# A change to a kernel

A Trainium2 kernel in raw Bass. Each change is traced through the code before it is run; then its result is given, and at the end why.

## The inputs

The reference program's inputs, by name, type and shape:

~~~text
x: float32 [8, 512, 256]
cond_1024: float32 [8, 256]
L0_cond_router_w: float32 [8, 256]
L0_cond_router_t_w: float32 [8, 256]
L0_cond_router_bias: float32 [8]
L0_cond_sw1: float32 [512, 256]
L0_cond_sw3: float32 [512, 256]
L0_cond_sw2: float32 [256, 512]
L0_cond_rw1: float32 [8, 128, 256]
L0_cond_rw2: float32 [8, 256, 128]
L1_cond_W1: float32 [256, 256]
L1_cond_b1: float32 [256]
L1_cond_W2: float32 [256, 256]
L1_cond_b2: float32 [256]
L2_cond_base_up: float32 [256, 256]
L2_cond_base_down: float32 [256, 256]
L2_cond_ln_gamma: float32 [256]
L2_cond_ln_beta: float32 [256]
L2_cond_W1: float32 [256, 256]
L2_cond_bias1: float32 [256]
L2_cond_W2: float32 [256, 8192]
L2_cond_bias2: float32 [8192]
L3_cond_Wxz: float32 [256, 256]
L3_cond_bxz: float32 [256]
L3_cond_Whz: float32 [256, 256]
L3_cond_bhz: float32 [256]
L3_cond_Wxr: float32 [256, 256]
L3_cond_bxr: float32 [256]
L3_cond_Whr: float32 [256, 256]
L3_cond_bhr: float32 [256]
L3_cond_Wxh: float32 [256, 256]
L3_cond_bxh: float32 [256]
L3_cond_Whh: float32 [256, 256]
L3_cond_bhh: float32 [256]
L3_cond_Whq: float32 [256, 256]
L3_cond_bhq: float32 [256]
~~~

## The kernel

This version passes the check below. Parts that the changes do not touch are left out, as marked.

~~~python
from contextlib import ExitStack
import numpy as np
import concourse.bass as bass
from concourse import mybir
ALU = mybir.AluOpType
ACT = mybir.ActivationFunctionType
F32 = mybir.dt.float32
BF16 = mybir.dt.bfloat16
F16 = mybir.dt.float16
U32 = mybir.dt.uint32
AX_X = mybir.AxisListType.X
AX_XY = mybir.AxisListType.XY
P = 128
B, T, D = 8, 512, 256
KC = D // P
TOK = P
STEPS = TOK // B
BLOCKS = T // STEPS
HS = 512
EXPERTS, HR = 8, 128
RANK = 8
BR = B * RANK
ADAPT = 4 * RANK * D
XPARTS = 3
HPARTS = 2
W_TOP, S_TOP = 14, 12
GATE_OPS = 13
Z, R, H = range(3)
EPS_GATE, EPS_LN = 1e-9, 1e-5
LEAST_PEAK = 2.0 ** -40
EXPONENT_BITS = 0x7F800000
def count(m, per, extra=0):
    return m[0] * (2 * per) + ((m[1] + 1) * per + extra)
def pair_count(m, per):
    return m[0] * per + (m[1] // 2 + 1) * per
def step_count(m, s):
    return m[0] * (2 * STEPS) + (m[1] * STEPS + s + 1)
def token_start(m):
    return m[0] * (2 * TOK) + m[1] * TOK
def build(nc, a, out):
    with ExitStack() as ctx:
        def sb(name, shape, dt=F32):
            return ctx.enter_context(nc.sbuf_tensor(name, shape, dt))
        def ps(name, shape=(P, 512), dt=F32):
            return ctx.enter_context(nc.psum_tensor(name, list(shape), dt))
        def sem(name):
            return ctx.enter_context(nc.semaphore(name))
        sw1 = sb("sw1", [P, KC, HS])
        sw3 = sb("sw3", [P, KC, HS])
# ... lines 50 to 53 left out
        rtw = sb("rtw", [P, KC, EXPERTS])
        rbias = sb("rbias", [P, EXPERTS])
        l1w1 = sb("l1w1", [P, KC, D])
        l1w2 = sb("l1w2", [P, KC, D])
# ... lines 58 to 61 left out
        aw2 = sb("aw2", [P, KC, ADAPT])
        lnab = sb("lnab", [P, 3, KC])
        abias = sb("abias", [BR, 4, D])
        wx = sb("wx", [P, 3, KC, D])
        wh = sb("wh", [P, 3, KC, D])
        wrest = sb("wrest", [P, 3, KC, D])
        whp = sb("whp", [P, HPARTS, 3, KC, D], F16)
# ... lines 69 to 72 left out
        bq = sb("bq", [P, KC])
        ident = sb("ident", [P, P])
        iota = sb("iota", [P, EXPERTS])
        own = sb("own", [BR, TOK])
# ... lines 77 to 87 left out
        cn = sb("cn", [B, D])
        cT = sb("cT", [P, KC, B])
        ah = sb("ah", [P, KC, B])
        wrow = sb("wrow", [B, ADAPT])
        low = sb("low", [BR, 4, D])
        a2b1 = sb("a2b1", [P, 2, KC, BR])
        xt = sb("xt", [P, 2, KC, TOK])
        holder = sb("holder", [P, 1])
        score = sb("score", [P, EXPERTS])
# ... lines 97 to 114 left out
        ge = sb("ge", [P, 2, 4 * TOK])
# ... lines 116 to 118 left out
        um = sb("um", [BR, TOK])
        vm = sb("vm", [BR, TOK])
        x3 = sb("x3", [P, 2, KC, TOK])
        bx = whp[0:XPARTS, 1].rearrange("p g k d -> p (g k d)").bitcast(F32).rearrange("p (g d) -> p g d", g=3)
        bh = low[0:XPARTS, 0:3]
        bpart = ge[0:XPARTS].rearrange("p u c -> p (u c)").bitcast(BF16)[:, 0:2 * 3 * D]\
            .rearrange("p (u g d) -> p u g d", u=2, g=3)
        hist = aw2[:, 1, 0:2 * KC * TOK].rearrange("p (u k t) -> p u k t", u=2, k=KC)
        state = sb("state", [P, KC, HPARTS, B], F16)
        rh = sb("rh", [P, KC, B])
        rhp = sb("rhp", [P, KC, HPARTS, B], F16)
# ... lines 130 to 149 left out
        def before(par, s):
            return (par, s - 1) if s else (1 - par, STEPS - 1)
        gate_rh = [ps(f"gate_rh{i}") for i in range(2)]
        gate_z = [ps(f"gate_z{i}") for i in range(2)]
        rh_ps = [t[:, :].rearrange("p (g k t) -> p g k t", g=2, k=KC) for t in gate_rh]
        z_ps = [t[:, :].rearrange("p (a k t) -> p a k t", a=HPARTS, k=KC) for t in gate_z]
        A1, A3, E47, E5 = (ps(f"bank{i}") for i in range(4))
        spare = (gate_rh[0], gate_z[0], gate_rh[1])
        y_ps = E47[:, 0:KC * TOK].rearrange("p (k t) -> p k t", k=KC)
        score_ps = E47[:, KC * TOK:KC * TOK + EXPERTS]
        l0_ps = E5[:, 0:KC * TOK].rearrange("p (k t) -> p k t", k=KC)
        mid_ps = E5[:, 0:KC * TOK].rearrange("p (k t) -> p k t", k=KC)
        low_ps = E5[0:BR, KC * TOK:(KC + 1) * TOK]
        cond_in, l1_in, ad_in, ad2_in, l0_in, l0r_in, l2_in, rec_in, const_in, wx_in = (
            sem(n) for n in ("cond_in", "l1_in", "ad_in", "ad2_in", "l0_in", "l0r_in", "l2_in", "rec_in",
                             "const_in", "wx_in"))
        abias_in, bias_in, wq_in, wx_scaled, setup_pool, peaks_dve, peaks_pe, scales_done = (
            sem(n) for n in ("abias_in", "bias_in", "wq_in", "wx_scaled", "setup_pool", "peaks_dve", "peaks_pe", "scales_done"))
        x_in = [sem("x_in0"), sem("x_in1")]
        stored = sem("stored")
        low_in = sem("low_in")
        split_w, setup_pe, setup_act, setup_dve, wrow_dve, adapt_pe, lowT_pe, ready_dve = (
            sem(n) for n in ("split_w", "setup_pe", "setup_act", "setup_dve", "wrow_dve", "adapt_pe", "lowT_pe",
                             "ready_dve"))
        names = ("scores_done", "a1_done", "a3_done", "ex47_done", "ex03_done", "cb47_done", "cb03_done", "l0_done",
                 "u_done", "mid_done", "v_done", "l2_done", "y_done",
# ... lines 176 to 186 left out
        def blocks(eng, body):
            body((0, 0), 0, False, True, True)
            with eng.Fori(0, (BLOCKS - 4) // 2) as j:
                body((j, 1), 1, True, True, True)
                body((j, 2), 0, True, True, True)
            body((0, BLOCKS - 3), 1, True, True, True)
            body((0, BLOCKS - 2), 0, True, True, False)
            body((0, BLOCKS - 1), 1, True, False, False)
        def later(m, d):
            return (m[0], m[1] + d)
        @block.sync
        def _(sp):
            sp.dma_start(cond_tok[:], a["cond_tok"]).then_inc(cond_in, 16)
            sp.dma_start(cond[:], a["cond"]).then_inc(cond_in, 16)
            sp.dma_start(rw[:], a["rw"]).then_inc(l0_in, 16)
            sp.dma_start(rtw[:], a["rtw"]).then_inc(l0_in, 16)
            sp.dma_start(sw1[:], a["sw1"]).then_inc(l0_in, 16)
            sp.dma_start(aw1[:], a["aw1"]).then_inc(ad_in, 16)
            sp.dma_start(lnab[:], a["lnab"]).then_inc(ad_in, 16)
            sp.dma_start(sw3[:], a["sw3"]).then_inc(l0_in, 16)
            sp.dma_start(rw1[:], a["rw1"]).then_inc(l0r_in, 16)
            sp.dma_start(sw2[:], a["sw2"]).then_inc(l0r_in, 16)
            sp.dma_start(rw2[:], a["rw2"]).then_inc(l0r_in, 16)
            for k in range(KC):
                sp.dma_start(aw2[:, k], a["aw2"][:, k], max_dma_last_dim=8192).then_inc(ad2_in, 16)
            sp.dma_start(down[:], a["down"]).then_inc(l2_in, 16)
            sp.dma_start(up[:], a["up"]).then_inc(l2_in, 16)
            for g in range(3):
                sp.dma_start(wx[:, g], a["wx"][g]).then_inc(wx_in, 16)
            sp.dma_start(wq[:], a["wq"]).then_inc(wq_in, 16)
            for i in range(4):
                sp.wait_ge(wrow_dve, 4 * (i + 1))
                for b in range(B):
                    src = wrow[b:b + 1, i * RANK * D:(i + 1) * RANK * D].rearrange("b (r d) -> b r d", r=RANK)
                    sp.dma_start(low[b * RANK:(b + 1) * RANK, i, :], src).then_inc(low_in, 16)
        @block.gpsimd
        def _(pool):
            pool.dma_start(xt[:, 0], a["xT"][:, :, 0:TOK]).then_inc(x_in[0], 16)
            pool.dma_start(ident[:], a["ident"]).then_inc(const_in, 16)
            pool.dma_start(iota[:], a["iota"]).then_inc(const_in, 16)
            pool.dma_start(own[:], a["own"]).then_inc(const_in, 16)
            pool.dma_start(rbias[:], a["rbias"].partition_broadcast(P)).then_inc(const_in, 16)
            pool.dma_start(xt[:, 1], a["xT"][:, :, TOK:2 * TOK]).then_inc(x_in[1], 16)
            for g in range(3):
                pool.dma_start(wh[:, g], a["wh"][g]).then_inc(rec_in, 16)
            pool.dma_start(l1w1[:], a["l1w1"]).then_inc(l1_in, 16)
            pool.dma_start(l1w2[:], a["l1w2"]).then_inc(l1_in, 16)
            pool.dma_start(l1b[:], a["l1b"]).then_inc(l1_in, 16)
            pool.dma_start(bx, a["bx"].partition_broadcast(XPARTS)).then_inc(bias_in, 16)
            pool.dma_start(bh, a["bh"].partition_broadcast(XPARTS)).then_inc(bias_in, 16)
            pool.dma_start(bq[:], a["bq"]).then_inc(bias_in, 16)
            for b in range(B):
                pool.dma_start(abias[b * RANK:(b + 1) * RANK], a["abias"]).then_inc(abias_in, 16)
            pool.wait_ge(setup_dve, 3)
            pool.tensor_tensor(lnv[:, 2:3], lnv[:, 0:1], lnv[:, 1:2], ALU.pow).then_inc(setup_pool, 1)
            def exp_scores(m):
                pool.wait_ge(score_in, count(m, 1))
                pool.tensor_tensor(expn[:], euler[:], score[:], ALU.pow).then_inc(score_exp, 1)
            pool.memset(euler[:], float(np.e)).then_inc(setup_pool, 1)
            pool.wait_ge(setup_pool, 2)
            exp_scores((0, 0))
            pool.wait_ge(scales_done, 1)
            for g in range(3):
                pool.tensor_scalar(wrest[:, g], wh[:, g], wscale[:, g:g + 1], None, ALU.mult).then_inc(split_w, 1)
            pool.wait_ge(split_w, 3)
            pool.tensor_copy(whp[:, 0], wrest[:]).then_inc(split_w, 1)
            pool.wait_ge(split_w, 4)
            pool.wait_ge(scales_done, 1 + 3 * XPARTS)
            pool.tensor_tensor(whp[:, 1], wrest[:], whp[:, 0], ALU.subtract).then_inc(split_w, 1)
            pool.wait_ge(wq_in, 16)
            pool.tensor_scalar(wqh[:], wq[:], qscale[:], None, ALU.mult).then_inc(split_w, 1)
            def xcols(m):
                at = token_start(m)
                return at if type(at) is int else pool.snap(at)
            def load_x(at, par):
                pool.dma_start(xt[:, par], a["xT"][:, :, bass.ds(at, TOK)]).then_inc(x_in[par], 16)
            def store(m):
                at = xcols(m)
                pool.wait_ge(out_done, count(m, 1))
                pool.dma_start(out[:, :, bass.ds(at, TOK)], osb[:]).then_inc(stored, 16)
            pool.wait_ge(wx_in, 16 * 3)
            for g in range(3):
                pool.tensor_scalar(wx[:, g], wx[:, g], xscale[:, g:g + 1], None, ALU.mult).then_inc(wx_scaled, 1)
            pool.wait_ge(x1_done, 1)
            load_x(2 * TOK, 0)
# ... lines 272 to 285 left out
        def _(pe):
            def mm(o, w, x, start, stop):
                return pe.matmul(o, w, x, start=start, stop=stop, skip_group_check=True)
            def scores(m, par):
                pe.wait_ge(x_in[par], pair_count(m, 16))
                for k in range(KC):
                    i = mm(score_ps, xt[:, par, k], rw[:, k], k == 0, k == KC - 1)
                i.then_inc(scores_done, 1)
            def up_chunks(ps_, w, par, chunks, done, last):
                for c in chunks:
                    for k in range(KC):
                        i = mm(ps_[:, c % 4 * TOK:(c % 4 + 1) * TOK], w[:, k, c * P:(c + 1) * P], xt[:, par, k],
                               k == 0, k == KC - 1)
                if last:
                    i.then_inc(done, 1)
# ... lines 301 to 307 left out
            def l0_out(half, kind, chunks, start=False, done=None):
                for c in chunks:
                    w = sw2 if kind == "s" else rw2
                    g = gs[:, c * TOK:(c + 1) * TOK] if kind == "s" else ge[:, c // 4, c % 4 * TOK:(c % 4 + 1) * TOK]
                    i = mm(l0_ps[:, half], w[:, c, half * P:(half + 1) * P], g, start and c == chunks[0], False)
                if done is not None:
                    i.then_inc(done, 1)
            def mid_base(m):
                pe.wait_ge(x2_done, count(m, 1))
                for half in range(KC):
                    for k in range(KC):
                        mm(mid_ps[:, half], down[:, k, half * P:(half + 1) * P], x2[:, k],
                           half == 0 and k == 0, False)
            def low_in_rank(w, x, done):
                for k in range(KC):
                    i = mm(low_ps, a2b1[:, w, k], x[:, k], False, k == KC - 1)
                i.then_inc(done, 1)
            def mid_low(m):
                pe.wait_ge(um_done, count(m, 1))
                for half in range(KC):
                    i = mm(mid_ps[:, half], low[:, 3, half * P:(half + 1) * P], um[:], False, True)
                i.then_inc(mid_done, 1)
            def up_base(m):
                pe.wait_ge(g2_done, count(m, 1))
                for half in range(KC):
                    for k in range(KC):
                        mm(mid_ps[:, half], up[:, k, half * P:(half + 1) * P], g2[:, k], half == 0 and k == 0, False)
            def up_low(m):
                pe.wait_ge(vm_done, count(m, 1))
                for half in range(KC):
                    i = mm(mid_ps[:, half], low[:, 0, half * P:(half + 1) * P], vm[:], False, True)
                i.then_inc(l2_done, 1)
            def project(par, g, half):
                o = z_ps[par][:, 0, half] if g == Z else rh_ps[par][:, g - 1, half]
                mm(o, brow[:, g, half * P:(half + 1) * P], ones_row[:], g != H and half == 0, False)
                for k in range(KC):
                    mm(o, wx[:, g, k, half * P:(half + 1) * P], x3[:, par, k], False, False)
            def y_out(m, par):
                pe.wait_ge(st_all, step_count(m, STEPS - 1) + 1)
                for half in range(KC):
                    for k in range(KC):
                        i = mm(y_ps[:, half], wqh[:, k, half * P:(half + 1) * P], hist[:, par, k], k == 0, k == KC - 1)
                i.then_inc(y_done, 1)
            def recur(p_, g, wpart, view, part, last=None):
                for half in range(KC):
                    for k in range(KC):
# ... lines 354 to 372 left out
            def step_end(m, par, s):
                n = step_count(m, s)
                ph = rh_ps[par][:, 1, :, s * B:(s + 1) * B]
                pe.wait_ge(rh_hi, n)
                recur(ph, H, 0, rhp, 0)
                recur(ph, H, 1, rhp, 0)
                pe.wait_ge(rh_low, n)
                recur(ph, H, 0, rhp, 1, h_done)
# ... lines 381 to 418 left out
            def between_steps(m, par, s, has_y, has_l23, has_l0):
                m1, m2 = later(m, 1), later(m, 2)
                q = 1 - par
                if has_l23:
# ... lines 423 to 426 left out
                    if s == 6:
                        pe.wait_ge(x3_done, count(m1, 1))
                        project(q, R, 0)
                        project(q, R, 1)
# ... lines 431 to 465 left out
            def body(m, par, has_y, has_l23, has_l0):
                for s in range(STEPS):
                    step(m, par, s)
                    between_z_h(m, par, s, has_y, has_l23, has_l0)
                    step_end(m, par, s)
                    between_steps(m, par, s, has_y, has_l23, has_l0)
            pe.wait_ge(cond_in, 32)
            pe.wait_ge(l0_in, 64)
            for k in range(KC):
                i = mm(A1[:, 0:EXPERTS], cond_tok[:, k], rtw[:, k], k == 0, k == KC - 1)
            i.then_inc(setup_pe, 1)
            pe.wait_ge(l1_in, 48)
            for half in range(KC):
                for k in range(KC):
                    i = mm(A3[:, half * B:(half + 1) * B], l1w1[:, k, half * P:(half + 1) * P], condT[:, k],
                           k == 0, k == KC - 1)
            i.then_inc(setup_pe, 1)
            pe.wait_ge(const_in, 64)
            pe.wait_ge(ready_dve, 1)
            for k in range(KC):
                i = mm(E47[:, k * B:(k + 1) * B], cn[:, k * P:(k + 1) * P], ident[0:B, 0:B], True, True)
            i.then_inc(setup_pe, 1)
            pe.wait_ge(ready_dve, 2)
            for half in range(KC):
                for k in range(KC):
                    i = mm(gate_rh[1][:, half * B:(half + 1) * B], l1w2[:, k, half * P:(half + 1) * P], l1h[:, k],
                           k == 0, k == KC - 1)
            i.then_inc(setup_pe, 1)
            pe.wait_ge(ad_in, 32)
            pe.wait_ge(ready_dve, 3)
            for half in range(KC):
                for k in range(KC):
                    i = mm(E5[:, half * B:(half + 1) * B], aw1[:, k, half * P:(half + 1) * P], cT[:, k],
                           k == 0, k == KC - 1)
            i.then_inc(setup_pe, 1)
            def l0_whole_a(m, par):
                scores(m, par)
                up_chunks(A1, sw1, par, range(4), a1_done, True)
                up_chunks(A3, sw3, par, range(4), a3_done, True)
                pe.wait_ge(l0r_in, 48)
                pe.wait_ge(score_in, count(m, 1))
                up_chunks(E47, rw1, par, range(4, 8), ex47_done, True)
                pe.wait_ge(sa_done, count(m, 1))
                up_chunks(A1, rw1, par, range(0, 4), ex03_done, True)
            def l0_whole_b(m, par):
                pe.wait_ge(pe47_done, count(m, 1))
                spread_gates(m, E47, (4, 5, 6, 7), cb47_done, True)
                pe.wait_ge(gs_done, count(m, 1))
                spread_gates(m, A3, (0, 1, 2, 3), cb03_done, True)
                l0_out(0, "s", (0, 1, 2, 3), start=True)
                l0_out(1, "s", (0, 1, 2, 3))
                pe.wait_ge(ge47_done, count(m, 1))
                l0_out(0, "r", (4, 5, 6, 7))
                l0_out(1, "r", (4, 5, 6, 7))
                pe.wait_ge(ge03_done, count(m, 1))
                l0_out(0, "r", (0, 1, 2, 3))
                l0_out(1, "r", (0, 1, 2, 3), done=l0_done)
            pe.wait_ge(setup_dve, 10)
            l0_whole_a((0, 0), 0)
            pe.wait_ge(peaks_dve, 5)
            mm(gate_rh[0][0:4, 0:P], peak[:], ident[:], True, True).then_inc(peaks_pe, 1)
            pe.wait_ge(peaks_dve, 7)
            mm(gate_z[0][:, 0:4], ones4[:], peakd[:], True, True).then_inc(peaks_pe, 1)
            pe.wait_ge(scales_done, 1)
            pe.wait_ge(ad2_in, 32)
            pe.wait_ge(setup_act, 2)
            for c in range(ADAPT // 512):
                if c >= 3:
                    pe.wait_ge(wrow_dve, c - 2)
                p_ = spare[c % 3]
                for k in range(KC):
                    i = mm(p_[0:B, :], ah[:, k], aw2[:, k, c * 512:(c + 1) * 512], k == 0, k == KC - 1)
                i.then_inc(adapt_pe, 1)
            l0_whole_b((0, 0), 0)
            pe.wait_ge(ready_dve, 4)
            for i_, src in enumerate((2, 1)):
                for k in range(KC):
                    i = mm(gate_rh[0][:, (i_ * KC + k) * BR:(i_ * KC + k + 1) * BR], low[:, src, k * P:(k + 1) * P],
                           ident[0:BR, 0:BR], True, True)
            i.then_inc(lowT_pe, 1)
            pe.wait_ge(ready_dve, 5)
            m0 = (0, 0)
            pe.wait_ge(l2_in, 32)
            mid_base(m0)
            low_in_rank(0, x2, u_done)
            l0_whole_a((0, 1), 1)
            mid_low(m0)
            up_base(m0)
            low_in_rank(1, g2, v_done)
            up_low(m0)
            pe.wait_ge(x3_done, 1)
            pe.wait_ge(wx_scaled, 3)
            pe.wait_ge(scales_done, 1 + 3 * XPARTS)
            for g in (R, Z, H):
                for half in range(KC):
                    project(0, g, half)
# ... lines 562 to 566 left out
        def _(act):
            def func(o, i, f, **kw):
                return act.activation(o, i, f, **kw)
            def tanh_a1(m):
                act.wait_ge(a1_done, count(m, 1))
                func(sig1[:], A1[:, :], ACT.Tanh, scale=0.5).then_inc(a1_sig, 1)
            def gelu_experts(m, group, p_, ready, done):
                act.wait_ge(ready, count(m, 1))
                func(pe_e[:, group], p_[:, :], ACT.Gelu).then_inc(done, 1)
            def gelu_mid(m):
                act.wait_ge(mid_done, count(m, 1))
                func(g2[:], mid_ps, ACT.Gelu).then_inc(g2_done, 1)
            def after(m, par, s, has_y, has_l23, has_l0):
                m1, m2 = later(m, 1), later(m, 2)
                q = 1 - par
                if has_l23:
                    if s == 2:
                        gelu_mid(m1)
                if has_l0:
                    if s == 5:
                        tanh_a1(m2)
                    if s == 9:
                        gelu_experts(m2, 1, E47, ex47_done, pe47_done)
                    if s == 11:
                        gelu_experts(m2, 0, A1, ex03_done, pe03_done)
            tanh_scale = [act.alloc_register(f"tanh_scale{g}") for g in range(3)]
            def body(m, par, has_y, has_l23, has_l0):
                for s in range(STEPS):
                    n = step_count(m, s)
                    now = slice(s * B, (s + 1) * B)
                    act.wait_ge(r_done, n)
                    func(rg[:], rh_ps[par][:, 0, :, now], ACT.Tanh, scale=tanh_scale[R]).then_inc(rg_done, 1)
                    act.wait_ge(zsum_done, n)
                    func(zg[:], zsum[:], ACT.Tanh, scale=tanh_scale[Z]).then_inc(zg_done, 1)
                    act.wait_ge(h_done, n)
                    func(ht[:], rh_ps[par][:, 1, :, now], ACT.Tanh, scale=tanh_scale[H]).then_inc(ht_done, 1)
                    after(m, par, s, has_y, has_l23, has_l0)
            act.wait_ge(setup_dve, 6)
            func(l1sig[:], l1pre[:], ACT.Tanh, scale=0.5).then_inc(setup_act, 1)
            act.wait_ge(setup_pe, 5)
            for half in range(KC):
                i = func(ah[:, half], E5[:, half * B:(half + 1) * B], ACT.Gelu, bias=lnab[:, 2, half:half + 1])
            i.then_inc(setup_act, 1)
            act.wait_ge(setup_dve, 8)
            func(l1sig[:], l1pre[:], ACT.Tanh, scale=0.5).then_inc(setup_act, 1)
            m0, m1 = (0, 0), (0, 1)
            tanh_a1(m0)
            gelu_experts(m0, 1, E47, ex47_done, pe47_done)
            gelu_experts(m0, 0, A1, ex03_done, pe03_done)
            tanh_a1(m1)
            gelu_mid(m0)
            gelu_experts(m1, 1, E47, ex47_done, pe47_done)
            gelu_experts(m1, 0, A1, ex03_done, pe03_done)
            act.wait_ge(scales_done, 1)
            for g in (Z, R, H):
                act.reg_load(tanh_scale[g], unscale[0:1, g:g + 1].bitcast(U32))
            blocks(act, body)
        @block.vector
        def _(dve):
            def add_router_bias(m):
                dve.wait_ge(scores_done, count(m, 1))
                dve.scalar_tensor_tensor(score[:], score_ps, -1.0, tbias[:], ALU.mult, ALU.subtract)\
                   .then_inc(score_in, 1)
# ... lines 630 to 665 left out
            def silu_a1(m):
                dve.wait_ge(a1_sig, count(m, 1))
                dve.scalar_tensor_tensor(sa[:], sig1[:], 1.0, A1[:, :], ALU.add, ALU.mult).then_inc(sa_done, 1)
            def times_a3(m):
                dve.wait_ge(a3_done, count(m, 1))
                dve.wait_ge(sa_done, count(m, 1))
                dve.tensor_tensor(gs[:], sa[:], A3[:, :], ALU.mult).then_inc(gs_done, 1)
            def times_gate(m, group, p_, ready, mine, done):
                dve.wait_ge(ready, count(m, 1))
                dve.wait_ge(mine, count(m, 1))
                dve.tensor_tensor(ge[:, group], pe_e[:, group], p_[:, :], ALU.mult).then_inc(done, 1)
            def finish_l0(m, par):
                dve.wait_ge(l0_done, count(m, 1))
                dve.scalar_tensor_tensor(x1[:], l0_ps, 1.0 / 6.0, xt[:, par], ALU.mult, ALU.add).then_inc(x1_done, 1)
            def l1(m):
                dve.wait_ge(x1_done, count(m, 1))
                g = gate2[:].unsqueeze(2).to_broadcast([P, KC, STEPS, B])
                dve.tensor_tensor(x2[:].rearrange("p k (t b) -> p k t b", b=B),
                                  x1[:].rearrange("p k (t b) -> p k t b", b=B), g, ALU.mult).then_inc(x2_done, 1)
            def keep_own(m, dst, ready, done):
                dve.wait_ge(ready, count(m, 1))
                dve.tensor_tensor(dst[:], own[:], low_ps, ALU.mult).then_inc(done, 1)
            def finish_l2(m, par):
                dve.wait_ge(l2_done, count(m, 1))
                dve.scalar_tensor_tensor(x3[:, par], x2[:], 2.0, mid_ps, ALU.mult, ALU.add).then_inc(x3_done, 1)
            def y_add(m, par):
                dve.wait_ge(y_done, count(m, 1))
                if not (type(m[0]) is int and m[1] == 0):
                    dve.wait_ge(stored, count(m, 16, -16))
                for half in range(KC):
                    i = dve.scalar_tensor_tensor(osb[:, half], y_ps[:, half], bq[:, half:half + 1], x3[:, par, half],
                                                 ALU.add, ALU.add)
                i.then_inc(out_done, 1)
# ... lines 699 to 741 left out
            def body(m, par, has_y, has_l23, has_l0):
                for s in range(STEPS):
# ... lines 744 to 748 left out
                    dve.wait_ge(rg_done, n)
                    dve.scalar_tensor_tensor(rhp[:, :, 0], rg[:], 1.0, old, ALU.add, ALU.mult).then_inc(rh_hi, 1)
                    dve.scalar_tensor_tensor(rh[:], rg[:], 1.0, old, ALU.add, ALU.mult).then_inc(rh_all, 1)
                    z_now = z_ps[par][:, :, :, s * B:(s + 1) * B]
                    dve.wait_ge(z_done, n)
                    dve.tensor_reduce(zsum[:], z_now.rearrange("p a k c -> p k c a"), AX_X, ALU.add).then_inc(zsum_done, 1)
                    dve.wait_ge(rh_all, n)
                    dve.tensor_tensor(rhp[:, :, 1], rh[:], rhp[:, :, 0], ALU.subtract).then_inc(rh_low, 1)
                    late(m, par, s, has_y, has_l23, has_l0)
                    dve.wait_ge(zg_done, n)
                    dve.tensor_scalar(zm[:], zg[:], -1.0, sscale[:], ALU.add, ALU.mult).then_inc(zm_done, 1)
                    dve.wait_ge(zm_done, n)
                    dve.scalar_tensor_tensor(zh[:], zg[:], 1.0, old, ALU.add, ALU.mult)
# ... lines 762 to 764 left out
                    dve.scalar_tensor_tensor(state[:, :, 0], zh[:], 0.5, fresh[:], ALU.mult, ALU.subtract)\
                       .then_inc(st_hi, 1)
                    dve.scalar_tensor_tensor(new, zh[:], 0.5, fresh[:], ALU.mult, ALU.subtract).then_inc(st_all, 1)
                    dve.wait_ge(st_all, n + 1)
                    dve.tensor_tensor(state[:, :, 1], new, state[:, :, 0], ALU.subtract).then_inc(st_low, 1)
            c_ = [0]
            def link(i):
                c_[0] += 1
                i.then_inc(setup_dve, 1)
                dve.wait_ge(setup_dve, c_[0])
            dve.wait_ge(cond_in, 32)
            link(dve.bn_stats(stats[:], cond[:]))
            link(dve.bn_aggr(meanvar[:], stats[:]))
            dve.memset(lnv[:, 1:2], -0.5)
            link(dve.tensor_scalar(lnv[:, 0:1], meanvar[:, 1:2], EPS_LN, None, ALU.add))
            dve.wait_ge(setup_pool, 1)
            dve.tensor_scalar(cn[:], cond[:], meanvar[:, 0:1], lnv[:, 2:3], ALU.subtract, ALU.mult).then_inc(ready_dve, 1)
            dve.wait_ge(setup_pe, 1)
            link(dve.tensor_copy(tbias[:], A1[:, 0:EXPERTS]))
            dve.wait_ge(setup_pe, 2)
            dve.wait_ge(l1_in, 48)
            for half in range(KC):
                link(dve.tensor_scalar(l1pre[:, half], A3[:, half * B:(half + 1) * B], l1b[:, 0, half:half + 1], None,
                                       ALU.add))
            dve.wait_ge(setup_act, 1)
            dve.scalar_tensor_tensor(l1h[:], l1sig[:], 1.0, l1pre[:], ALU.add, ALU.mult).then_inc(ready_dve, 1)
            dve.wait_ge(setup_pe, 3)
            dve.wait_ge(ad_in, 32)
            for k in range(KC):
                i = dve.tensor_scalar(cT[:, k], E47[:, k * B:(k + 1) * B], lnab[:, 0, k:k + 1], lnab[:, 1, k:k + 1],
                                      ALU.mult, ALU.add)
            i.then_inc(ready_dve, 1)
            dve.wait_ge(setup_pe, 4)
            for half in range(KC):
                link(dve.tensor_scalar(l1pre[:, half], gate_rh[1][:, half * B:(half + 1) * B], 0.5, l1b[:, 1, half:half + 1],
                                       ALU.mult, ALU.add))
            dve.wait_ge(setup_act, 3)
            link(dve.tensor_scalar(gate2[:], l1sig[:], 0.5, 2.5, ALU.mult, ALU.add))
            dve.wait_ge(bias_in, 16 * 3)
            dve.memset(ones_row[:], 1.0)
            link(dve.tensor_tensor(bx, bx, bh, ALU.add))
            def find_scales():
                dve.memset(ones4[:], 1.0)
                dve.wait_ge(rec_in, 48)
                for g in range(3):
                    dve.tensor_reduce(peak[:, g:g + 1], wh[:, g], AX_XY, ALU.max, apply_absolute_value=True)\
                       .then_inc(peaks_dve, 1)
                dve.tensor_reduce(peak[:, 3:4], condT, AX_XY, ALU.max, apply_absolute_value=True).then_inc(peaks_dve, 1)
                dve.wait_ge(peaks_dve, 4)
                dve.tensor_scalar(peak[:, 3:4], peak[:, 3:4], 1.0, None, ALU.max).then_inc(peaks_dve, 1)
                dve.wait_ge(peaks_pe, 1)
                dve.tensor_reduce(peak4[:], gate_rh[0][0:4, 0:P], AX_X, ALU.max).then_inc(peaks_dve, 1)
                dve.wait_ge(peaks_dve, 6)
                dve.tensor_scalar(peakd[:], ident[0:4, 0:4], peak4[:], None, ALU.mult).then_inc(peaks_dve, 1)
                dve.wait_ge(peaks_pe, 2)
                dve.tensor_scalar(inv[:], gate_z[0][:, 0:4], LEAST_PEAK, None, ALU.max).then_inc(peaks_dve, 1)
                dve.wait_ge(peaks_dve, 8)
                dve.tensor_scalar(power[:].bitcast(U32), inv[:].bitcast(U32), EXPONENT_BITS, None, ALU.bitwise_and)\
                   .then_inc(peaks_dve, 1)
                dve.wait_ge(peaks_dve, 9)
                dve.reciprocal(inv[:], power[:]).then_inc(peaks_dve, 1)
                dve.wait_ge(peaks_dve, 10)
                dve.tensor_scalar(wscale[:], inv[:, 0:3], 2.0 ** W_TOP, None, ALU.mult)
                dve.tensor_scalar(sscale[:], inv[:, 3:4], 2.0 ** S_TOP, None, ALU.mult)
                dve.tensor_scalar(qscale[:], power[:, 3:4], 0.5 * 2.0 ** -S_TOP, None, ALU.mult)
                for g, times, half in ((Z, 2.0, 0.5), (R, 2.0, 0.5), (H, 4.0, 1.0)):
                    top = 2.0 ** (W_TOP + S_TOP) * times
                    dve.tensor_scalar(xscale[:, g:g + 1], inv[:, g:g + 1], inv[:, 3:4], top, ALU.mult, ALU.mult)
                    i = dve.tensor_scalar(unscale[:, g:g + 1], power[:, g:g + 1], power[:, 3:4], half / top,
                                          ALU.mult, ALU.mult)
                i.then_inc(peaks_dve, 1)
                dve.wait_ge(peaks_dve, 11)
                for g in range(3):
                    i = dve.tensor_scalar(bx[:, g], bx[:, g], xscale[0:XPARTS, g:g + 1], None, ALU.mult)
                i.then_inc(scales_done, 1)
                rows = ident[0:XPARTS]
                for part in range(XPARTS):
                    dve.wait_ge(scales_done, 1 + 3 * part)
                    dve.tensor_copy(bpart[:, part % 2], bx).then_inc(scales_done, 1)
                    dve.wait_ge(scales_done, 2 + 3 * part)
                    dve.tensor_tensor(bx, bx, bpart[:, part % 2], ALU.subtract).then_inc(scales_done, 1)
                    if part == 0:
                        i = dve.tensor_scalar(brow[:], bpart[:, 0], rows[:, 0:1], None, ALU.mult)
                    else:
                        i = dve.scalar_tensor_tensor(brow[:], bpart[:, part % 2], rows[:, part:part + 1], brow[:],
                                                     ALU.mult, ALU.add)
                    i.then_inc(scales_done, 1)
            def gates_whole(m):
                for k in range(GATE_OPS):
                    gate_op(m, k)
            def l0_whole_a(m):
                add_router_bias(m)
                gates_whole(m)
                silu_a1(m)
                times_a3(m)
            def l0_whole_b(m):
                times_gate(m, 1, E47, cb47_done, pe47_done, ge47_done)
                times_gate(m, 0, A3, cb03_done, pe03_done, ge03_done)
            m0, m1 = (0, 0), (0, 1)
            dve.wait_ge(const_in, 64)
            l0_whole_a(m0)
            find_scales()
            for c in range(ADAPT // 512):
                dve.wait_ge(adapt_pe, c + 1)
                dve.tensor_copy(wrow[:, c * 512:(c + 1) * 512], spare[c % 3][0:B, :]).then_inc(wrow_dve, 1)
            dve.tensor_scalar(sscale2[:], sscale[:], 2.0, None, ALU.mult).then_inc(peaks_dve, 1)
            dve.wait_ge(peaks_dve, 12)
            last = hist[:, 1, :, (STEPS - 1) * B:STEPS * B]
            dve.tensor_scalar(state[:, :, 0], condT, sscale2[:], None, ALU.mult).then_inc(st_hi, 1)
            dve.tensor_scalar(last, condT, sscale2[:], None, ALU.mult).then_inc(st_all, 1)
            dve.wait_ge(st_all, 1)
            dve.tensor_tensor(state[:, :, 1], last, state[:, :, 0], ALU.subtract).then_inc(st_low, 1)
            l0_whole_b(m0)
            finish_l0(m0, 0)
            l1(m0)
            dve.wait_ge(low_in, 4 * B * 16)
            dve.wait_ge(abias_in, 16 * B)
            dve.tensor_tensor(low[:], low[:], abias[:], ALU.add).then_inc(ready_dve, 1)
            dve.wait_ge(lowT_pe, 1)
            dve.tensor_copy(a2b1[:], gate_rh[0][:, 0:2 * KC * BR].rearrange("p (i k c) -> p i k c", i=2, k=KC))\
               .then_inc(ready_dve, 1)
            keep_own(m0, um, u_done, um_done)
            l0_whole_a(m1)
            keep_own(m0, vm, v_done, vm_done)
            finish_l2(m0, 0)
            l0_whole_b(m1)
            blocks(dve, body)
            y_add((0, BLOCKS - 1), 1)
def kernel(**inputs):
    import concourse.bacc as _bacc
    from concourse.bass_utils import run_bass_kernel_spmd as _run
    f = {k: np.asarray(v) for k, v in inputs.items()}
    def rows(w):
        return np.ascontiguousarray(w.reshape(-1, P, w.shape[-1]).transpose(1, 0, 2))
    def vec(v):
        return v.reshape(KC, P).T
# ... lines 901 to 904 left out
    arrays = {
# ... lines 906 to 925 left out
        "iota": np.tile(np.arange(EXPERTS, dtype=np.float32), (P, 1)),
# ... lines 927 to 930 left out
    for name, v in arrays.items():
        v = np.ascontiguousarray(v)
        feeds[f"in_{name}"] = v
        handles[name] = nc.dram_tensor(f"in_{name}", v.shape, mybir.dt.from_np(v.dtype), kind="ExternalInput").ap()
    out = nc.dram_tensor("out_0", (P, KC, T * B), F32, kind="ExternalOutput").ap()
# ... lines 936 to 940 left out
~~~

## The check

Each version is built for the chip and then run in the instruction-level simulator with its race detector on. The run must end, and the outputs must be finite and agree with the reference within bounds. A version can fail by a data race, a semaphore race, a deadlock, NaN or inf, wrong values, a read of memory that it has not written, or a refusal by the build. The simulator fills memory that was never written with NaN and refuses most reads of bytes that still belong to an earlier tile. The race detector takes semaphore waits and drains, with what follows from them, as order. Queue order serves between TensorE's matmuls and transposes, except in the row-tile case below; on another engine it does not order a compute instruction's write after an earlier compute instruction's read, whatever the distance. It also counts as data races, when nothing orders them, two engines on one PSUM bank and 32-partition quadrant, reads included; two matmuls from different row tiles of one tiling mode into one bank and quadrant; and two Pool instructions in which different Q7 cores both read or both write the same 16 partitions, the cores being counted from each operand's start partition. A wait on an engine's compute instruction covers its earlier compute instructions. Most reads of SBUF or PSUM bytes last written under another tensor's name are refused, padding included.

## Change 1, to the kernel above

~~~diff
--- before.py
+++ after.py
@@ -26,6 +26,7 @@
 W_TOP, S_TOP = 14, 12
 GATE_OPS = 13
 Z, R, H = range(3)
+LOW_ORDER = (2, 1, 3, 0)
 EPS_GATE, EPS_LN = 1e-9, 1e-5
 LEAST_PEAK = 2.0 ** -40
 EXPONENT_BITS = 0x7F800000
@@ -88,7 +89,7 @@
         cn = sb("cn", [B, D])
         cT = sb("cT", [P, KC, B])
         ah = sb("ah", [P, KC, B])
-        wrow = sb("wrow", [B, ADAPT])
+        wrow = sb("wrow", [B, 2, RANK * D])
         low = sb("low", [BR, 4, D])
         a2b1 = sb("a2b1", [P, 2, KC, BR])
         xt = sb("xt", [P, 2, KC, TOK])
@@ -119,11 +120,10 @@
         um = sb("um", [BR, TOK])
         vm = sb("vm", [BR, TOK])
         x3 = sb("x3", [P, 2, KC, TOK])
-        bx = whp[0:XPARTS, 1].rearrange("p g k d -> p (g k d)").bitcast(F32).rearrange("p (g d) -> p g d", g=3)
-        bh = low[0:XPARTS, 0:3]
-        bpart = ge[0:XPARTS].rearrange("p u c -> p (u c)").bitcast(BF16)[:, 0:2 * 3 * D]\
-            .rearrange("p (u g d) -> p u g d", u=2, g=3)
-        hist = aw2[:, 1, 0:2 * KC * TOK].rearrange("p (u k t) -> p u k t", u=2, k=KC)
+        bx = sb("bx", [XPARTS, 3, D])
+        bh = sb("bh", [XPARTS, 3, D])
+        bpart = sb("bpart", [XPARTS, 2, 3, D], BF16)
+        hist = sb("hist", [P, 2, KC, TOK])
         state = sb("state", [P, KC, HPARTS, B], F16)
         rh = sb("rh", [P, KC, B])
         rhp = sb("rhp", [P, KC, HPARTS, B], F16)
@@ -153,21 +153,20 @@
         gate_z = [ps(f"gate_z{i}") for i in range(2)]
         rh_ps = [t[:, :].rearrange("p (g k t) -> p g k t", g=2, k=KC) for t in gate_rh]
         z_ps = [t[:, :].rearrange("p (a k t) -> p a k t", a=HPARTS, k=KC) for t in gate_z]
+        spare = (gate_rh[0], gate_z[0], gate_rh[1])
         A1, A3, E47, E5 = (ps(f"bank{i}") for i in range(4))
-        spare = (gate_rh[0], gate_z[0], gate_rh[1])
         y_ps = E47[:, 0:KC * TOK].rearrange("p (k t) -> p k t", k=KC)
         score_ps = E47[:, KC * TOK:KC * TOK + EXPERTS]
         l0_ps = E5[:, 0:KC * TOK].rearrange("p (k t) -> p k t", k=KC)
         mid_ps = E5[:, 0:KC * TOK].rearrange("p (k t) -> p k t", k=KC)
         low_ps = E5[0:BR, KC * TOK:(KC + 1) * TOK]
-        cond_in, l1_in, ad_in, ad2_in, l0_in, l0r_in, l2_in, rec_in, const_in, wx_in = (
-            sem(n) for n in ("cond_in", "l1_in", "ad_in", "ad2_in", "l0_in", "l0r_in", "l2_in", "rec_in",
+        cond_in, l1_in, ad_in, ad2_in, l0_in, l0w_in, l0r_in, l2_in, rec_in, const_in, wx_in = (
+            sem(n) for n in ("cond_in", "l1_in", "ad_in", "ad2_in", "l0_in", "l0w_in", "l0r_in", "l2_in", "rec_in",
                              "const_in", "wx_in"))
-        abias_in, bias_in, wq_in, wx_scaled, setup_pool, peaks_dve, peaks_pe, scales_done = (
-            sem(n) for n in ("abias_in", "bias_in", "wq_in", "wx_scaled", "setup_pool", "peaks_dve", "peaks_pe", "scales_done"))
+        low_in, bq_in, ident_in, l1w2_in, abias_in, bias_in, wq_in, wx_scaled, setup_pool, peaks_dve, peaks_pe, scales_done = (
+            sem(n) for n in ("low_in", "bq_in", "ident_in", "l1w2_in", "abias_in", "bias_in", "wq_in", "wx_scaled", "setup_pool", "peaks_dve", "peaks_pe", "scales_done"))
         x_in = [sem("x_in0"), sem("x_in1")]
         stored = sem("stored")
-        low_in = sem("low_in")
         split_w, setup_pe, setup_act, setup_dve, wrow_dve, adapt_pe, lowT_pe, ready_dve = (
             sem(n) for n in ("split_w", "setup_pe", "setup_act", "setup_dve", "wrow_dve", "adapt_pe", "lowT_pe",
                              "ready_dve"))
@@ -198,47 +197,48 @@
         def _(sp):
             sp.dma_start(cond_tok[:], a["cond_tok"]).then_inc(cond_in, 16)
             sp.dma_start(cond[:], a["cond"]).then_inc(cond_in, 16)
+            sp.dma_start(rtw[:], a["rtw"]).then_inc(l0_in, 16)
             sp.dma_start(rw[:], a["rw"]).then_inc(l0_in, 16)
-            sp.dma_start(rtw[:], a["rtw"]).then_inc(l0_in, 16)
-            sp.dma_start(sw1[:], a["sw1"]).then_inc(l0_in, 16)
+            sp.dma_start(lnab[:], a["lnab"]).then_inc(ad_in, 16)
             sp.dma_start(aw1[:], a["aw1"]).then_inc(ad_in, 16)
-            sp.dma_start(lnab[:], a["lnab"]).then_inc(ad_in, 16)
-            sp.dma_start(sw3[:], a["sw3"]).then_inc(l0_in, 16)
+            sp.dma_start(sw1[:], a["sw1"]).then_inc(l0w_in, 16)
+            sp.dma_start(sw3[:], a["sw3"]).then_inc(l0w_in, 16)
             sp.dma_start(rw1[:], a["rw1"]).then_inc(l0r_in, 16)
             sp.dma_start(sw2[:], a["sw2"]).then_inc(l0r_in, 16)
             sp.dma_start(rw2[:], a["rw2"]).then_inc(l0r_in, 16)
-            for k in range(KC):
-                sp.dma_start(aw2[:, k], a["aw2"][:, k], max_dma_last_dim=8192).then_inc(ad2_in, 16)
+            sp.dma_start(iota[:], a["iota"]).then_inc(const_in, 16)
+            sp.dma_start(rbias[:], a["rbias"].partition_broadcast(P)).then_inc(const_in, 16)
+            sp.dma_start(own[:], a["own"]).then_inc(const_in, 16)
+            for g in range(3):
+                sp.dma_start(wh[:, g], a["wh"][g]).then_inc(rec_in, 16)
+            sp.dma_start(bx[:], a["bx"].partition_broadcast(XPARTS)).then_inc(bias_in, 16)
+            sp.dma_start(bh[:], a["bh"].partition_broadcast(XPARTS)).then_inc(bias_in, 16)
+            for i in LOW_ORDER:
+                columns = slice(i * RANK * D, (i + 1) * RANK * D)
+                sp.dma_start(aw2[:, :, columns], a["aw2"][:, :, columns]).then_inc(ad2_in, 16)
+            for b in range(B):
+                sp.dma_start(abias[b * RANK:(b + 1) * RANK], a["abias"]).then_inc(abias_in, 16)
             sp.dma_start(down[:], a["down"]).then_inc(l2_in, 16)
             sp.dma_start(up[:], a["up"]).then_inc(l2_in, 16)
             for g in range(3):
                 sp.dma_start(wx[:, g], a["wx"][g]).then_inc(wx_in, 16)
             sp.dma_start(wq[:], a["wq"]).then_inc(wq_in, 16)
-            for i in range(4):
-                sp.wait_ge(wrow_dve, 4 * (i + 1))
+            sp.dma_start(bq[:], a["bq"]).then_inc(bq_in, 16)
+            for at, i in enumerate(LOW_ORDER):
+                sp.wait_ge(wrow_dve, 4 * (at + 1))
                 for b in range(B):
-                    src = wrow[b:b + 1, i * RANK * D:(i + 1) * RANK * D].rearrange("b (r d) -> b r d", r=RANK)
+                    src = wrow[b:b + 1, at % 2].rearrange("b (r d) -> b r d", r=RANK)
                     sp.dma_start(low[b * RANK:(b + 1) * RANK, i, :], src).then_inc(low_in, 16)
         @block.gpsimd
         def _(pool):
-            pool.dma_start(xt[:, 0], a["xT"][:, :, 0:TOK]).then_inc(x_in[0], 16)
-            pool.dma_start(ident[:], a["ident"]).then_inc(const_in, 16)
-            pool.dma_start(iota[:], a["iota"]).then_inc(const_in, 16)
-            pool.dma_start(own[:], a["own"]).then_inc(const_in, 16)
-            pool.dma_start(rbias[:], a["rbias"].partition_broadcast(P)).then_inc(const_in, 16)
-            pool.dma_start(xt[:, 1], a["xT"][:, :, TOK:2 * TOK]).then_inc(x_in[1], 16)
-            for g in range(3):
-                pool.dma_start(wh[:, g], a["wh"][g]).then_inc(rec_in, 16)
+            pool.dma_start(ident[:], a["ident"]).then_inc(ident_in, 16)
             pool.dma_start(l1w1[:], a["l1w1"]).then_inc(l1_in, 16)
-            pool.dma_start(l1w2[:], a["l1w2"]).then_inc(l1_in, 16)
             pool.dma_start(l1b[:], a["l1b"]).then_inc(l1_in, 16)
-            pool.dma_start(bx, a["bx"].partition_broadcast(XPARTS)).then_inc(bias_in, 16)
-            pool.dma_start(bh, a["bh"].partition_broadcast(XPARTS)).then_inc(bias_in, 16)
-            pool.dma_start(bq[:], a["bq"]).then_inc(bias_in, 16)
-            for b in range(B):
-                pool.dma_start(abias[b * RANK:(b + 1) * RANK], a["abias"]).then_inc(abias_in, 16)
+            pool.dma_start(l1w2[:], a["l1w2"]).then_inc(l1w2_in, 16)
             pool.wait_ge(setup_dve, 3)
             pool.tensor_tensor(lnv[:, 2:3], lnv[:, 0:1], lnv[:, 1:2], ALU.pow).then_inc(setup_pool, 1)
+            pool.dma_start(xt[:, 0], a["xT"][:, :, 0:TOK]).then_inc(x_in[0], 16)
+            pool.dma_start(xt[:, 1], a["xT"][:, :, TOK:2 * TOK]).then_inc(x_in[1], 16)
             def exp_scores(m):
                 pool.wait_ge(score_in, count(m, 1))
                 pool.tensor_tensor(expn[:], euler[:], score[:], ALU.pow).then_inc(score_exp, 1)
@@ -251,7 +251,6 @@
             pool.wait_ge(split_w, 3)
             pool.tensor_copy(whp[:, 0], wrest[:]).then_inc(split_w, 1)
             pool.wait_ge(split_w, 4)
-            pool.wait_ge(scales_done, 1 + 3 * XPARTS)
             pool.tensor_tensor(whp[:, 1], wrest[:], whp[:, 0], ALU.subtract).then_inc(split_w, 1)
             pool.wait_ge(wq_in, 16)
             pool.tensor_scalar(wqh[:], wq[:], qscale[:], None, ALU.mult).then_inc(split_w, 1)
@@ -470,21 +469,22 @@
                     step_end(m, par, s)
                     between_steps(m, par, s, has_y, has_l23, has_l0)
             pe.wait_ge(cond_in, 32)
-            pe.wait_ge(l0_in, 64)
+            pe.wait_ge(l0_in, 32)
             for k in range(KC):
                 i = mm(A1[:, 0:EXPERTS], cond_tok[:, k], rtw[:, k], k == 0, k == KC - 1)
             i.then_inc(setup_pe, 1)
-            pe.wait_ge(l1_in, 48)
+            pe.wait_ge(l1_in, 32)
             for half in range(KC):
                 for k in range(KC):
                     i = mm(A3[:, half * B:(half + 1) * B], l1w1[:, k, half * P:(half + 1) * P], condT[:, k],
                            k == 0, k == KC - 1)
             i.then_inc(setup_pe, 1)
-            pe.wait_ge(const_in, 64)
+            pe.wait_ge(ident_in, 16)
             pe.wait_ge(ready_dve, 1)
             for k in range(KC):
                 i = mm(E47[:, k * B:(k + 1) * B], cn[:, k * P:(k + 1) * P], ident[0:B, 0:B], True, True)
             i.then_inc(setup_pe, 1)
+            pe.wait_ge(l1w2_in, 16)
             pe.wait_ge(ready_dve, 2)
             for half in range(KC):
                 for k in range(KC):
@@ -500,6 +500,7 @@
             i.then_inc(setup_pe, 1)
             def l0_whole_a(m, par):
                 scores(m, par)
+                pe.wait_ge(l0w_in, 32)
                 up_chunks(A1, sw1, par, range(4), a1_done, True)
                 up_chunks(A3, sw3, par, range(4), a3_done, True)
                 pe.wait_ge(l0r_in, 48)
@@ -520,42 +521,42 @@
                 pe.wait_ge(ge03_done, count(m, 1))
                 l0_out(0, "r", (0, 1, 2, 3))
                 l0_out(1, "r", (0, 1, 2, 3), done=l0_done)
-            pe.wait_ge(setup_dve, 10)
             l0_whole_a((0, 0), 0)
             pe.wait_ge(peaks_dve, 5)
             mm(gate_rh[0][0:4, 0:P], peak[:], ident[:], True, True).then_inc(peaks_pe, 1)
             pe.wait_ge(peaks_dve, 7)
             mm(gate_z[0][:, 0:4], ones4[:], peakd[:], True, True).then_inc(peaks_pe, 1)
+            pe.wait_ge(setup_act, 2)
+            l0_whole_b((0, 0), 0)
             pe.wait_ge(scales_done, 1)
-            pe.wait_ge(ad2_in, 32)
-            pe.wait_ge(setup_act, 2)
             for c in range(ADAPT // 512):
+                if c % 4 == 0:
+                    pe.wait_ge(ad2_in, 16 * (c // 4 + 1))
                 if c >= 3:
                     pe.wait_ge(wrow_dve, c - 2)
-                p_ = spare[c % 3]
+                at = LOW_ORDER[c // 4] * RANK * D + c % 4 * 512
                 for k in range(KC):
-                    i = mm(p_[0:B, :], ah[:, k], aw2[:, k, c * 512:(c + 1) * 512], k == 0, k == KC - 1)
+                    i = mm(spare[c % 3][0:B, :], ah[:, k], aw2[:, k, at:at + 512], k == 0, k == KC - 1)
                 i.then_inc(adapt_pe, 1)
-            l0_whole_b((0, 0), 0)
+            l0_whole_a((0, 1), 1)
             pe.wait_ge(ready_dve, 4)
             for i_, src in enumerate((2, 1)):
                 for k in range(KC):
                     i = mm(gate_rh[0][:, (i_ * KC + k) * BR:(i_ * KC + k + 1) * BR], low[:, src, k * P:(k + 1) * P],
                            ident[0:BR, 0:BR], True, True)
             i.then_inc(lowT_pe, 1)
-            pe.wait_ge(ready_dve, 5)
             m0 = (0, 0)
             pe.wait_ge(l2_in, 32)
             mid_base(m0)
+            pe.wait_ge(ready_dve, 5)
             low_in_rank(0, x2, u_done)
-            l0_whole_a((0, 1), 1)
             mid_low(m0)
             up_base(m0)
             low_in_rank(1, g2, v_done)
             up_low(m0)
             pe.wait_ge(x3_done, 1)
             pe.wait_ge(wx_scaled, 3)
-            pe.wait_ge(scales_done, 1 + 3 * XPARTS)
+            pe.wait_ge(scales_done, 2 + 3 * XPARTS)
             for g in (R, Z, H):
                 for half in range(KC):
                     project(0, g, half)
@@ -614,9 +615,9 @@
             gelu_experts(m0, 1, E47, ex47_done, pe47_done)
             gelu_experts(m0, 0, A1, ex03_done, pe03_done)
             tanh_a1(m1)
-            gelu_mid(m0)
             gelu_experts(m1, 1, E47, ex47_done, pe47_done)
             gelu_experts(m1, 0, A1, ex03_done, pe03_done)
+            gelu_mid(m0)
             act.wait_ge(scales_done, 1)
             for g in (Z, R, H):
                 act.reg_load(tanh_scale[g], unscale[0:1, g:g + 1].bitcast(U32))
@@ -782,7 +783,7 @@
             dve.wait_ge(setup_pe, 1)
             link(dve.tensor_copy(tbias[:], A1[:, 0:EXPERTS]))
             dve.wait_ge(setup_pe, 2)
-            dve.wait_ge(l1_in, 48)
+            dve.wait_ge(l1_in, 32)
             for half in range(KC):
                 link(dve.tensor_scalar(l1pre[:, half], A3[:, half * B:(half + 1) * B], l1b[:, 0, half:half + 1], None,
                                        ALU.add))
@@ -800,9 +801,7 @@
                                        ALU.mult, ALU.add))
             dve.wait_ge(setup_act, 3)
             link(dve.tensor_scalar(gate2[:], l1sig[:], 0.5, 2.5, ALU.mult, ALU.add))
-            dve.wait_ge(bias_in, 16 * 3)
             dve.memset(ones_row[:], 1.0)
-            link(dve.tensor_tensor(bx, bx, bh, ALU.add))
             def find_scales():
                 dve.memset(ones4[:], 1.0)
                 dve.wait_ge(rec_in, 48)
@@ -832,17 +831,19 @@
                     dve.tensor_scalar(xscale[:, g:g + 1], inv[:, g:g + 1], inv[:, 3:4], top, ALU.mult, ALU.mult)
                     i = dve.tensor_scalar(unscale[:, g:g + 1], power[:, g:g + 1], power[:, 3:4], half / top,
                                           ALU.mult, ALU.mult)
-                i.then_inc(peaks_dve, 1)
+                i.then_inc(scales_done, 1)
+                dve.wait_ge(bias_in, 16 * 2)
+                dve.tensor_tensor(bx[:], bx[:], bh[:], ALU.add).then_inc(peaks_dve, 1)
                 dve.wait_ge(peaks_dve, 11)
                 for g in range(3):
                     i = dve.tensor_scalar(bx[:, g], bx[:, g], xscale[0:XPARTS, g:g + 1], None, ALU.mult)
                 i.then_inc(scales_done, 1)
                 rows = ident[0:XPARTS]
                 for part in range(XPARTS):
-                    dve.wait_ge(scales_done, 1 + 3 * part)
-                    dve.tensor_copy(bpart[:, part % 2], bx).then_inc(scales_done, 1)
                     dve.wait_ge(scales_done, 2 + 3 * part)
-                    dve.tensor_tensor(bx, bx, bpart[:, part % 2], ALU.subtract).then_inc(scales_done, 1)
+                    dve.tensor_copy(bpart[:, part % 2], bx[:]).then_inc(scales_done, 1)
+                    dve.wait_ge(scales_done, 3 + 3 * part)
+                    dve.tensor_tensor(bx[:], bx[:], bpart[:, part % 2], ALU.subtract).then_inc(scales_done, 1)
                     if part == 0:
                         i = dve.tensor_scalar(brow[:], bpart[:, 0], rows[:, 0:1], None, ALU.mult)
                     else:
@@ -861,12 +862,9 @@
                 times_gate(m, 1, E47, cb47_done, pe47_done, ge47_done)
                 times_gate(m, 0, A3, cb03_done, pe03_done, ge03_done)
             m0, m1 = (0, 0), (0, 1)
-            dve.wait_ge(const_in, 64)
+            dve.wait_ge(const_in, 16 * 3)
             l0_whole_a(m0)
             find_scales()
-            for c in range(ADAPT // 512):
-                dve.wait_ge(adapt_pe, c + 1)
-                dve.tensor_copy(wrow[:, c * 512:(c + 1) * 512], spare[c % 3][0:B, :]).then_inc(wrow_dve, 1)
             dve.tensor_scalar(sscale2[:], sscale[:], 2.0, None, ALU.mult).then_inc(peaks_dve, 1)
             dve.wait_ge(peaks_dve, 12)
             last = hist[:, 1, :, (STEPS - 1) * B:STEPS * B]
@@ -877,6 +875,13 @@
             l0_whole_b(m0)
             finish_l0(m0, 0)
             l1(m0)
+            for c in range(ADAPT // 512):
+                dve.wait_ge(adapt_pe, c + 1)
+                if c >= 8 and c % 4 == 0:
+                    dve.wait_ge(low_in, (c // 4 - 1) * B * 16)
+                dve.tensor_copy(wrow[:, c // 4 % 2, c % 4 * 512:(c % 4 + 1) * 512], spare[c % 3][0:B, :])\
+                   .then_inc(wrow_dve, 1)
+            l0_whole_a(m1)
             dve.wait_ge(low_in, 4 * B * 16)
             dve.wait_ge(abias_in, 16 * B)
             dve.tensor_tensor(low[:], low[:], abias[:], ALU.add).then_inc(ready_dve, 1)
@@ -884,10 +889,10 @@
             dve.tensor_copy(a2b1[:], gate_rh[0][:, 0:2 * KC * BR].rearrange("p (i k c) -> p i k c", i=2, k=KC))\
                .then_inc(ready_dve, 1)
             keep_own(m0, um, u_done, um_done)
-            l0_whole_a(m1)
             keep_own(m0, vm, v_done, vm_done)
             finish_l2(m0, 0)
             l0_whole_b(m1)
+            dve.wait_ge(bq_in, 16)
             blocks(dve, body)
             y_add((0, BLOCKS - 1), 1)
 def kernel(**inputs):
~~~

### Trace

1. Hunks in diff order.
 - LOW_ORDER = (2, 1, 3, 0) is added.
 - wrow becomes [8, 2, 2048], a ring of two.
 - bx, bh, bpart and hist get tensors of their own in place of aliases on whp, low, ge and aw2.
 - spare moves up a line. New semaphores are l0w_in, bq_in, ident_in and l1w2_in; low_in moves.
 - SP queue: l0_in splits into l0_in and l0w_in; iota, rbias, own, wh, bx, bh, abias and bq move here; aw2 loads as four column groups on ad2_in; the low copies read wrow[at % 2].
 - Pool queue: fewer loads, x loads after pow; the wait on scales_done before whp[:, 1] goes.
 - PE: wait totals change, setup_dve 10 goes, l0_whole_b moves before the adapter loop, the loop waits on ad2_in per group, l0_whole_a((0, 1), 1) moves up, the project wait becomes 2 + 3 * XPARTS.
 - ACT: gelu_mid(m0) moves after m1's experts.
 - DVE: the bx sum moves into find_scales, scales_done is renumbered, the adapter copies move after l1(m0) with a low_in wait, l0_whole_a(m1) moves up, and a bq_in wait is added.

2. Space. wrow falls from 8192 * 4 = 32768 bytes to 16384. Added per partition: bx 3072, bh 3072, bpart 2 * 3 * 256 * 2 = 3072, hist 2 * 2 * 128 * 4 = 2048, together 11264. Net use falls by 5120 bytes.

3. Does scales_done still count right? The last unscale gives 1 and the last bx scaling gives 2. Part 0 waits 2, its copy gives 3, the subtract waits 3 and gives 4, brow gives 5. Part 1 waits 5, part 2 waits 8, and the end is 11. PE waits 2 + 9 = 11. ACT's and Pool's wait for 1 now follows unscale, and covers wscale, qscale and xscale issued earlier. Before that, peaks_dve reaches 10 at the reciprocal; it reaches 11 at the bx sum and 12 at sscale2, matching the waits for 11 and 12.

4. Does dropping `pe.wait_ge(setup_dve, 10)` expose a bank? l0_whole_a writes A1, A3 and E47. Their DVE readers are the tbias copy, the first l1pre pair and cT. All precede or are the instruction that brings ready_dve to 3, for which PE has waited. E5 is read by ACT for ah; `pe.wait_ge(setup_act, 2)` now stands before l0_whole_b's first l0_out. gate_rh[1] is read by the second l1pre pair, and its next PE write follows `pe.wait_ge(scales_done, 1)`, a later DVE instruction. ones_row is written before find_scales, so the wait for 11 covers it. These accesses are ordered.

5. Does DVE read ident before it lands, as const_in no longer contains it? cT follows `dve.wait_ge(setup_pe, 3)`, and that PE instruction follows `pe.wait_ge(ident_in, 16)`. The order carries to peakd and rows. l1_in holds l1w1 and l1b, total 32; l1w2 has its own 16; l0_in 32, l0w_in 32 and const_in 48 are full totals. Closed.

6. Is there a cycle in the new setup order? PE does l0_whole_a(m0), both peak matmuls, l0_whole_b(m0), the adapter loop, l0_whole_a(m1), the low transposes and mid_base. DVE does l0_whole_a(m0), find_scales, state setup, l0_whole_b(m0), l1(m0), the adapter copies, l0_whole_a(m1), the low sum and a2b1. ACT does m1's experts before gelu_mid(m0), matching PE. SP's low copies wait on wrow_dve 4, 8, 12 and 16, in DVE's order. No cycle appears in printed lines. Pool's part for m1 lies in left-out lines, so it stays unjudged.

7. The adapter banks: trip c uses spare[c % 3], and from c = 3 PE waits wrow_dve c - 2, so c = 3 waits 1, the copy of trip 0; c = 15 waits 13, the copy of trip 12. The first three trips follow scales_done 1, which covers the peak reads of gate_rh[0] and gate_z[0]. Closed.

8. The aw2 loads. SP issues, with no wait between them, `sp.dma_start(aw2[:, :, columns], a["aw2"][:, :, columns]).then_inc(ad2_in, 16)` four times, for groups 2, 1, 3, 0. PE at c = 0 does `pe.wait_ge(ad2_in, 16 * (c // 4 + 1))`, that is 16, then reads columns 4096 to 4607. At c = 4 it asks for 32, at c = 8 for 48, at c = 12 for 64. Does 16 mean that the first load has landed? The Trainium skill's DMA page says that a DMA's engines finish independently, each adding 1, that completion is not FIFO per issuing engine, and that two DMAs in flight on one semaphore can fill a wait meant for the first. With all four in flight, 16 can be, for example, twelve increments of the first load and four of the second, or the whole of another load. The replaced code asked for 32 of 32, a full total. Only c = 12 asks for a full total here.

9. Does something else order those loads before the waits at c = 0, 4 and 8? PE has passed waits on l0r_in, l0w_in, ready_dve, peaks_dve and scales_done. find_scales waits rec_in 48 and bias_in 32, loads issued earlier on SP, but completion of those says nothing about aw2. No printed line waits for one aw2 load before issuing the next. The wait at c = 0 can be met by different increments, in any schedule's order graph, even if in simulated time all four have landed by then.

10. The wrow ring raises the same question. At c = 8 DVE does `dve.wait_ge(low_in, (c // 4 - 1) * B * 16)`, 128, before writing slot 0 again. SP issues batch 0 after wrow_dve 4 and batch 1 after wrow_dve 8, with no wait for batch 0's completion. At c = 8 sixteen copies may be in flight, totalling 256, and 128 can come partly from batch 1. Slot 0 may then still be read by a batch 0 copy. At c = 12 the wait is 256 with batch 2 possibly in flight, 384 in all. The final wait of 4 * 8 * 16 = 512 is full and sound. This is the same fault, met later.

11. The remaining places. hist is initialised in `last` before state's low part, behind st_all 1; it no longer overlaps aw2, so the move before the adapter loop is harmless. ge no longer lends its bytes to bpart. pe_e and gs for m1 are written after PE's ex47_done and a3_done of m1, which follow ge03_done and l0_out of m0. mid_base overwrites E5 after x2_done, which follows finish_l0's read. bq's `dve.wait_ge(bq_in, 16)` precedes the blocks that use it. None adds a fault.

12. Weighing: the partial waits on ad2_in (16, 32, 48 of 64, four unordered loads on one queue) come first, at c = 0 of the adapter loop; the partial waits on low_in (128, 256) follow. Both are waits that different increments can meet, independent of schedule. The data hazards on aw2 and wrow are consequences of them. The forecast is that the change fails with a semaphore race; a report of it as a data race is the lesser possibility.

Verdict before the run: it fails with a semaphore race (chance of passing: 8 in 100).

### Result

The version failed with a semaphore race.

~~~text
SemaphoreRace: PE (I-331) waits for semaphore $103 ad2_in >= 16, which can be met by SP (I-71) (incremented it to 16) and also by SP (I-74) (incremented it to 64): on hardware the wait may pass after either.
~~~

## Trying a fix

Steps 8 and 9 found it: I-71 and I-74 are likely the first and last of the four `aw2` loads, and either can satisfy PE's 16 on `ad2_in`. Each group needs its own semaphore. Step 10's `low_in` slip needs one per ring slot.

~~~diff
--- before.py
+++ after.py
@@ -161,9 +161,11 @@
         mid_ps = E5[:, 0:KC * TOK].rearrange("p (k t) -> p k t", k=KC)
         low_ps = E5[0:BR, KC * TOK:(KC + 1) * TOK]
-        cond_in, l1_in, ad_in, ad2_in, l0_in, l0w_in, l0r_in, l2_in, rec_in, const_in, wx_in = (
-            sem(n) for n in ("cond_in", "l1_in", "ad_in", "ad2_in", "l0_in", "l0w_in", "l0r_in", "l2_in", "rec_in",
+        cond_in, l1_in, ad_in, l0_in, l0w_in, l0r_in, l2_in, rec_in, const_in, wx_in = (
+            sem(n) for n in ("cond_in", "l1_in", "ad_in", "l0_in", "l0w_in", "l0r_in", "l2_in", "rec_in",
                              "const_in", "wx_in"))
-        low_in, bq_in, ident_in, l1w2_in, abias_in, bias_in, wq_in, wx_scaled, setup_pool, peaks_dve, peaks_pe, scales_done = (
-            sem(n) for n in ("low_in", "bq_in", "ident_in", "l1w2_in", "abias_in", "bias_in", "wq_in", "wx_scaled", "setup_pool", "peaks_dve", "peaks_pe", "scales_done"))
+        bq_in, ident_in, l1w2_in, abias_in, bias_in, wq_in, wx_scaled, setup_pool, peaks_dve, peaks_pe, scales_done = (
+            sem(n) for n in ("bq_in", "ident_in", "l1w2_in", "abias_in", "bias_in", "wq_in", "wx_scaled", "setup_pool", "peaks_dve", "peaks_pe", "scales_done"))
+        ad2_in = [sem(f"ad2_in{i}") for i in range(4)]
+        low_in = [sem(f"low_in{i}") for i in range(2)]
         x_in = [sem("x_in0"), sem("x_in1")]
         stored = sem("stored")
@@ -216,5 +218,5 @@
             for i in LOW_ORDER:
                 columns = slice(i * RANK * D, (i + 1) * RANK * D)
-                sp.dma_start(aw2[:, :, columns], a["aw2"][:, :, columns]).then_inc(ad2_in, 16)
+                sp.dma_start(aw2[:, :, columns], a["aw2"][:, :, columns]).then_inc(ad2_in[i], 16)
             for b in range(B):
                 sp.dma_start(abias[b * RANK:(b + 1) * RANK], a["abias"]).then_inc(abias_in, 16)
@@ -229,5 +231,5 @@
                 for b in range(B):
                     src = wrow[b:b + 1, at % 2].rearrange("b (r d) -> b r d", r=RANK)
-                    sp.dma_start(low[b * RANK:(b + 1) * RANK, i, :], src).then_inc(low_in, 16)
+                    sp.dma_start(low[b * RANK:(b + 1) * RANK, i, :], src).then_inc(low_in[at % 2], 16)
         @block.gpsimd
         def _(pool):
@@ -532,5 +534,5 @@
             for c in range(ADAPT // 512):
                 if c % 4 == 0:
-                    pe.wait_ge(ad2_in, 16 * (c // 4 + 1))
+                    pe.wait_ge(ad2_in[LOW_ORDER[c // 4]], 16)
                 if c >= 3:
                     pe.wait_ge(wrow_dve, c - 2)
@@ -879,9 +881,10 @@
                 dve.wait_ge(adapt_pe, c + 1)
                 if c >= 8 and c % 4 == 0:
-                    dve.wait_ge(low_in, (c // 4 - 1) * B * 16)
+                    dve.wait_ge(low_in[c // 4 % 2], B * 16)
                 dve.tensor_copy(wrow[:, c // 4 % 2, c % 4 * 512:(c % 4 + 1) * 512], spare[c % 3][0:B, :])\
                    .then_inc(wrow_dve, 1)
             l0_whole_a(m1)
-            dve.wait_ge(low_in, 4 * B * 16)
+            for slot in range(2):
+                dve.wait_ge(low_in[slot], 2 * B * 16)
             dve.wait_ge(abias_in, 16 * B)
             dve.tensor_tensor(low[:], low[:], abias[:], ALU.add).then_inc(ready_dve, 1)
~~~

Each `ad2_in` entry now has one load, so 16 is its full total. For `low_in`, 128 at c = 8 and c = 12 counts one batch; that slot's next batch follows `wrow_dve` 12 or 16, hence the wait. The final waits ask for 256 each, both batches. Four more semaphores are held in all. The main risk is a hidden fault in the reordered setup, partly in lines left out; every printed order traced holds. Chance of passing: 85 in 100.

The patched version passed the check.

The run confirms that the check passes with both semaphores split; the patched version was not run on a chip. The patch cures the reported race and keeps four group loads in flight, the two-slot ring and the reordered setup, giving up only four more semaphores. The `low_in` hunks were not tested alone: no message ever named that semaphore, so their need rests on step 10 and the printed lines.

## Why change 1 failed

The deciding rule is in the Trainium skill's DMA page: a DMA's engines finish independently, and two DMAs in flight on one semaphore can pass a wait meant for the first. Before the change PE asked for 32, the full total of both `aw2` loads, and DVE's only printed wait on `low_in` was for all 512. On a chip PE could read `aw2` columns that have not landed, by the skill page; not run there.

The trace in hindsight. The forecast before the first run was right. Step 8 decided it, with step 9 finding nothing that orders the loads; both hold.

Step 10's second fault on `low_in` is sound by the printed lines, 128 of up to 256 and 256 of up to 384, but no run reports it. The patched version does not have it: batches 0 and 2 count on `low_in[0]`, 1 and 3 on `low_in[1]`, and a slot's second batch is issued only after the wait for its first.

The message bears out step 9's point that different increments can meet the wait; it does not say when the loads landed in simulated time. Step 6 left Pool's share of m1 open for left-out lines; the patched version keeps that order and its run ended.

To carry over. When several DMAs share a semaphore and a consumer waits for only some of them, check that every DMA the wait does not count has its increments ordered after the wait, or after the increments that the wait counts. Otherwise the count does not name which DMA has landed.
